# A change to a kernel

A Trainium2 kernel in raw Bass for eight cores. Each change is traced through the code before it is run; then its result is given, and at the end why.

## The inputs

From the reference program:

~~~python
kernel_name = 'mk_prb_d1_jaxref_1024_4d715f'
def setup_inputs(seed: int = 0):
    np.random.seed(seed)
    _w = jnp.asarray
    def _L0_attn_setup():
        import jax, jax.numpy as jnp
        import numpy as np
        NUM_HEADS = 16
        EPS = 1e-05
        key = jax.random.key(seed)
        ks = jax.random.split(key, 9)
        B, S, D = (2, 2048, 1024)
        s = 1.0 / np.sqrt(D)
        return {'x': jax.random.normal(ks[0], (B, S, D), dtype=jnp.float32), 'Wq': jax.random.uniform(ks[1], (D, D), jnp.float32, -s, s), 'bq': jax.random.uniform(ks[2], (D,), jnp.float32, -s, s), 'Wk': jax.random.uniform(ks[3], (D, D), jnp.float32, -s, s), 'bk': jax.random.uniform(ks[4], (D,), jnp.float32, -s, s), 'Wv': jax.random.uniform(ks[5], (D, D), jnp.float32, -s, s), 'bv': jax.random.uniform(ks[6], (D,), jnp.float32, -s, s), 'Wo': jax.random.uniform(ks[7], (D, D), jnp.float32, -s, s), 'bo': jax.random.uniform(ks[8], (D,), jnp.float32, -s, s)}
    _L0_attn_in = _L0_attn_setup()
    def _L0_ffn_setup():
        import jax, jax.numpy as jnp
        import numpy as np
        LN_EPS = 1e-12
        key = jax.random.key(seed)
        ks = jax.random.split(key, 8)
        B, S, H, I, E = (4, 2048, 1024, 4096, 8)
        sH = 1.0 / np.sqrt(H)
        sI = 1.0 / np.sqrt(I)
        return {'hidden_states': jax.random.normal(ks[0], (B, S, H), dtype=jnp.float32), 'Wr': jax.random.uniform(ks[1], (E, H), jnp.float32, -sH, sH), 'W1': jax.random.uniform(ks[2], (E, H, I), jnp.float32, -sH, sH), 'b1': jax.random.uniform(ks[3], (E, I), jnp.float32, -sH, sH), 'Wo': jax.random.uniform(ks[4], (I, H), jnp.float32, -sI, sI), 'bo': jax.random.uniform(ks[5], (H,), jnp.float32, -sI, sI), 'gamma': jnp.ones((H,), jnp.float32), 'beta': jnp.zeros((H,), jnp.float32)}
    _L0_ffn_in = _L0_ffn_setup()
    _d = {
        "L0_attn_x": _L0_attn_in["x"],
        "L0_attn_Wq": _L0_attn_in["Wq"],
        "L0_attn_bq": _L0_attn_in["bq"],
        "L0_attn_Wk": _L0_attn_in["Wk"],
        "L0_attn_bk": _L0_attn_in["bk"],
        "L0_attn_Wv": _L0_attn_in["Wv"],
        "L0_attn_bv": _L0_attn_in["bv"],
        "L0_attn_Wo": _L0_attn_in["Wo"],
        "L0_attn_bo": _L0_attn_in["bo"],
        "L0_ffn_Wr": _L0_ffn_in["Wr"],
        "L0_ffn_W1": _L0_ffn_in["W1"],
        "L0_ffn_b1": _L0_ffn_in["b1"],
        "L0_ffn_Wo": _L0_ffn_in["Wo"],
        "L0_ffn_bo": _L0_ffn_in["bo"],
        "L0_ffn_gamma": _L0_ffn_in["gamma"],
        "L0_ffn_beta": _L0_ffn_in["beta"],
    }
    _x0 = _d["L0_attn_x"]
    _d["L0_attn_x"] = jax.random.normal(jax.random.fold_in(jax.random.key(seed), 1), (4, 4096, 1024), dtype=_x0.dtype)
    del _x0
    return _d
~~~

## The kernel

This version passes the check below. Parts that the changes do not touch are left out, as marked.

~~~python
import numpy as np
import ml_dtypes
from contextlib import ExitStack
import concourse.bass as bass
import concourse.mybir as mybir
from concourse.bass_utils import run_bass_kernel_spmd
F32 = mybir.dt.float32
BF16 = mybir.dt.bfloat16
I32 = mybir.dt.int32
AF = mybir.ActivationFunctionType
ALU = mybir.AluOpType
AX = mybir.AxisListType.X
BF = ml_dtypes.bfloat16
D = 1024
S = 4096
T = 2048
NE = 8
NP = 8
CAP = 288
NSLOT = NE * CAP
NBLK = NSLOT // 128
NPASS = 8
XR = 864
HR = 768
EPS1 = 1e-5
EPS3 = 1e-12
def groups_first():
    out = []
    for k in range(4):
        out.append([("Q", k), ("K", k), ("K", 4 + k), ("V", k), ("NQ", k), ("NK", k),
                    ("V", 4 + k), ("NK", 4 + k)])
    return out
def groups_fill(g):
    out = [("Q", i) for i in range(4)] + [("K", i) for i in range(8)]
    out += [("V", 0), ("V", 1)] + [("NQ", i) for i in range(4)] + [("V", 2), ("V", 3)]
    out += [("NK", i) for i in range(4)] + [("V", 4), ("V", 5)]
    out += [("NK", i) for i in range(4, 8)] + [("V", 6), ("V", 7)]
    if g == 1:
        out.append(("RT", 0))
    return out
def n_units(kind):
    return 8 if kind in ("Q", "K", "V") else 1
def base_of(g):
    return 32 * g + (1 if g >= 2 else 0)
def index_of(g):
    seq = [x for blk in groups_first() for x in blk] if g == 0 else groups_fill(g)
    return {key: base_of(g) + i for i, key in enumerate(seq)}
def n_parts(kind):
    return {"V": 4, "RT": 2}.get(kind, 1)
def n_steps(kind):
    return {"Q": 8, "K": 8, "V": 2}.get(kind, 1)
# ... lines 52 to 56 left out
        kind = two[0][0]
# ... lines 58 to 61 left out
    def spread(rate):
        plan, at, credit = [[] for _ in range(128)], 0, 0.0
        for n in range(124):
            credit = min(credit + rate, 3.0)
            if at < len(runs) and runs[at] is None:
                at += 1
                continue
            while at < len(runs) and runs[at] and credit >= 1 and len(plan[n]) < 2:
                if plan[n] and plan[n][-1][:3] != runs[at][:3]:
                    break
                plan[n].append(runs[at])
                at += 1
                credit -= 1
        return plan, at >= len(runs) - 1
    rate = 1.0
    while not spread(rate)[1]:
        rate += 0.01
    return spread(rate)[0]
def build():
    nc = bass.Bass("TRN2", target_bir_lowering=False)
    x_h = nc.dram_tensor("xseq", [S, D], F32, kind="ExternalInput").ap()
    wq_h = nc.dram_tensor("wq_c", [NP, 128, 1024], F32, kind="ExternalInput").ap()
    wk_h = nc.dram_tensor("wk_c", [NP, 128, 1024], F32, kind="ExternalInput").ap()
    wv_h = nc.dram_tensor("wv_c", [NP, 128, 1024], F32, kind="ExternalInput").ap()
    wo_h = nc.dram_tensor("wo_c", [128, 8 * 1024], F32, kind="ExternalInput").ap()
    sm_h = nc.dram_tensor("small_c", [128, 344], F32, kind="ExternalInput").ap()
    w1_h = nc.dram_tensor("w1_c", [NE * 16, 128, 2048], F32, kind="ExternalInput").ap()
    wo2_h = nc.dram_tensor("wo2_c", [16, 128, 2048], F32, kind="ExternalInput").ap()
    bo_h = nc.dram_tensor("bo_b", [128, D], F32, kind="ExternalInput").ap()
    bo2_h = nc.dram_tensor("bo2_b", [128, D], F32, kind="ExternalInput").ap()
    ga_h = nc.dram_tensor("ga_b", [128, D], F32, kind="ExternalInput").ap()
    be_h = nc.dram_tensor("be_b", [128, D], F32, kind="ExternalInput").ap()
    y_h = nc.dram_tensor("y", [T, D], F32, kind="ExternalOutput").ap()
    xn_scr = nc.dram_tensor("xn_scr", [T, D], BF16, kind="Internal").ap()
    xb_scr = nc.dram_tensor("xb_scr", [T, D], F32, kind="Internal").ap()
    res_scr = nc.dram_tensor("res_scr", [T, D], F32, kind="Internal").ap()
    w1bf = nc.dram_tensor("w1bf", [NE * 16, 128, 2048], BF16, kind="Internal").ap()
    wo2bf = nc.dram_tensor("wo2bf", [16, 128, 2048], BF16, kind="Internal").ap()
    cf = np.zeros((128, 145), dtype=np.float32)
    cf[:, 0:128] = np.eye(128)
    cf[:, 128:136] = 8.0 - np.arange(8)
    cf[:, 136:144] = CAP * np.arange(8) - 1.0
    cf[:, 144] = np.arange(128)
    iota_c = nc.inline_tensor(np.ascontiguousarray(np.broadcast_to(np.arange(128, dtype=np.float32), (128, 128))),
                              name="iota_c").ap()
    cf_c = nc.inline_tensor(cf, name="cf_c").ap()
    cb = np.zeros((128, 384), dtype=BF)
    cb[:, 0:128] = np.eye(128)
    cb[:64, 128:192] = 1
    cb[64:, 192:256] = 1
    cb[:, 256:384] = np.triu(np.ones((128, 128)))
    cb_c = nc.inline_tensor(cb, name="cb_c").ap()
    ctx = ExitStack()
    with ctx:
        E = ctx.enter_context
        def sb(stack, name, cols, dt):
            return stack.enter_context(nc.sbuf_tensor(name, [128, cols], dt))
        constf = sb(ctx, "constf", 145, F32)
        constb = sb(ctx, "constb", 384, BF16)
        small = sb(ctx, "small", 344, F32)
        idf, w8, ecol = constf[:, 0:128], constf[:, 128:136], constf[:, 136:144]
        iota, rowid = constf[:, 0:128], constf[:, 144:145]
        idb, bones, up = constb[:, 0:128], constb[:, 128:256], constb[:, 256:384]
        wrt, b1s = small[:, 0:64], small[:, 64:320]
        bqs, bks, bvs = small[:, 320:328], small[:, 328:336], small[:, 336:344]
        epsA = sb(ctx, "epsA", 1, F32)
        epsC = sb(ctx, "epsC", 1, F32)
        bn = [sb(ctx, f"bn{j}", 12, F32) for j in range(2)]
        mv = [sb(ctx, f"mv{j}", 2, F32) for j in range(2)]
        sd = [sb(ctx, f"sd{j}", 1, F32) for j in range(2)]
        rs = [sb(ctx, f"rs{j}", 1, F32) for j in range(2)]
        nmr = [sb(ctx, f"nmr{j}", 1, F32) for j in range(2)]
        nta = sb(ctx, "nta", 1, F32)
        ntb = sb(ctx, "ntb", 1, F32)
        mx = sb(ctx, "mx", 12, F32)
        mq = sb(ctx, "mq", 1, F32)
        mk = sb(ctx, "mk", 1, F32)
        msw = sb(ctx, "msw", 1, F32)
        msi = sb(ctx, "msi", 1, I32)
        negm = [sb(ctx, f"negm{j}", 1, F32) for j in range(2)]
        srow = sb(ctx, "srow", 16, F32)
        sblk = sb(ctx, "sblk", 16, F32)
        npi = sb(ctx, "npi", 1, I32)
        idxg = sb(ctx, "idxg", NBLK, I32)
        idxs = sb(ctx, "idxs", NBLK, I32)
        st_x = ExitStack()
        xnT = sb(st_x, "xnT", 8 * S, BF16)
        st_x.close()
        wo2 = sb(ctx, "wo2", 32 * 1024, BF16)
        st_a = ExitStack()
        O_u = sb(st_a, "O_u", 16 * 1024, BF16)
        wo = sb(st_a, "wo", 8 * 1024, BF16)
        st_a.close()
        st_a = ExitStack()
        xtf = [sb(st_a, f"xtf{j}", D, F32) for j in range(2)]
        st_a.close()
        st_a = ExitStack()
        xe = [sb(st_a, f"xe{j}", D, BF16) for j in range(4)]
        xeT = sb(st_a, "xeT", 7168, BF16)
        xb = [sb(st_a, f"xb{j}", D, F32) for j in range(2)]
        rb = [sb(st_a, f"rb{j}", D, F32) for j in range(2)]
        gas = sb(st_a, "gas", D, F32)
        bes = sb(st_a, "bes", D, F32)
        st_a.close()
        st_a = ExitStack()
        oneR2 = sb(st_a, "oneR2", 2048, BF16)
        oneB2 = sb(st_a, "oneB2", 16 * 54, BF16)
        lsum2 = sb(st_a, "lsum2", 54, F32)
        ltok2 = sb(st_a, "ltok2", 18, F32)
        lout2 = sb(st_a, "lout2", 18, F32)
        st_a.close()
        E(nc.sbuf_tensor("ow_region", [128, 24 * 1024], BF16))
        st_w = ExitStack()
        stA = sb(st_w, "stA", 512, F32)
        stB = sb(st_w, "stB", 512, F32)
        sums = sb(st_w, "sums", 512, F32)
        rec = sb(st_w, "rec", 512, F32)
        ones = sb(st_w, "ones", 128, BF16)
        smask = sb(st_w, "smask", 128, F32)
        lg = sb(st_w, "lg", 128, F32)
        lm = sb(st_w, "lm", 16, F32)
        eq = sb(st_w, "eq", 128, F32)
        oh = sb(st_w, "oh", 128, BF16)
        pc = sb(st_w, "pc", 256, F32)
        cum = sb(st_w, "cum", 128, F32)
        rk = sb(st_w, "rk", 128, F32)
        rsel = sb(st_w, "rsel", 16, F32)
        dsel = sb(st_w, "dsel", 16, F32)
        cmx = sb(st_w, "cmx", 1, F32)
        cnp = sb(st_w, "cnp", 1, F32)
        st_w.close()
        st_w = ExitStack()
        sb(st_w, "upto_rec", 2048, F32)
        oneR = sb(st_w, "oneR", 2048, BF16)
        oneB = sb(st_w, "oneB", 16 * 54, BF16)
        lsum = sb(st_w, "lsum", 54, F32)
        ltok = sb(st_w, "ltok", 18, F32)
        lout = sb(st_w, "lout", 18, F32)
        st_w.close()
        w1r = [sb(ctx, f"w1r{j}", 2048, BF16) for j in range(4)]
        st_b = ExitStack()
        KT = [None, None]
        QT = [None, None]
        V = [None, None]
# ... lines 206 to 214 left out
        P = [sb(st_c, f"P{j}", 1024, BF16) for j in range(6)]
# ... lines 216 to 236 left out
        def ps(stack, name, cols, dt):
            return stack.enter_context(nc.psum_tensor(name, [128, cols], dt))
# ... lines 239 to 241 left out
        fb = [ps(pa, f"fb{j}", 512, F32) for j in range(2)]
        pa.close()
        pa = ExitStack()
        tp1 = [ps(pa, f"tp1_{j}", 1024, F32) for j in range(2)]
        pb = ps(pa, "pb", 1024, BF16)
        lgp = ps(pa, "lgp", 512, F32)
        pa.close()
        pa = ExitStack()
        yp = [ps(pa, f"yp{j}", 1024, F32) for j in range(2)]
        zp = [ps(pa, f"zp{j}", 512, F32) for j in range(2)]
        xp = [ps(pa, f"xp{j}", 1024, BF16) for j in range(2)]
        pa.close()
        def sem(name):
            return E(nc.semaphore(name))
        s_cst = sem("s_cst")
        s_bos = sem("s_bos")
        s_ms = sem("s_ms")
        s_xl = [sem(f"s_xl{j}") for j in range(4)]
        s_st = sem("s_st")
        s_sq = sem("s_sq")
        s_nm = sem("s_nm")
        s_tr = sem("s_tr")
        s_xf = sem("s_xf")
        s_xo = sem("s_xo")
        s_xp = sem("s_xp")
        s_rt = sem("s_rt")
        s_nr = sem("s_nr")
        s_xns = [sem(f"s_xns{j}") for j in range(2)]
        s_xbs = [sem(f"s_xbs{j}") for j in range(2)]
        s_w = [sem(f"s_w{j}") for j in range(2)]
        s_F = sem("s_F")
        s_E = sem("s_E")
        s_E0 = sem("s_E0")
        s_sqr = sem("s_sqr")
        s_ng = sem("s_ng")
        s_S = sem("s_S")
        s_P = sem("s_P")
        s_X = sem("s_X")
        s_H = sem("s_H")
        s_V = sem("s_V")
        s_cp = sem("s_cp")
        s_O = sem("s_O")
        s_d = sem("s_d")
        s_lg = sem("s_lg")
        s_oh = sem("s_oh")
        s_dst = sem("s_dst")
        s_io = sem("s_io")
        s_li = sem("s_li")
        s_lp = sem("s_lp")
        s_wo = sem("s_wo")
        s_w1c = [sem(f"s_w1c{j}") for j in range(4)]
# ... lines 293 to 350 left out
        def squares_upto(g, key):
            kind, i = key
            if g == 0:
                return 3 * (i % 4) + (1 if kind == "NQ" else 2 if i < 4 else 3)
            return 12 + 3 * (g - 1) + (1 if kind == "NQ" else 2 if i < 4 else 3)
        def square_slot(g, key):
            kind, i = key
            if g == 0:
                return 0 if kind == "NQ" else 1 if i < 4 else 2
            return i % 4
        def blocks_of_step(e):
            lo = (CAP * (e - 1)) // 128 if e >= 1 else 0
            return list(range(lo, CAP * e // 128)) if e >= 1 else []
        def loads_of_step(e):
            if e + 1 >= NE:
                return []
            lo = -(-CAP * (e + 1) // 128)
            return list(range(lo, -(-CAP * (e + 2) // 128)))
# ... lines 369 to 377 left out
        def sp_ffn_weights(sy):
            for k in range(NE * 16):
                if k >= 8:
                    sy.wait_ge(f_Z, 2 * (k - 8) + 2)
                sy.dma_start(out=w1r[k % 8][:, :], in_=w1bf[k]).then_inc(f_w[k % 8], 16)
        def meet(eng):
            eng.sem_inc(b_in, 1)
            eng.wait_ge(b_go, 1)
            eng.sem_inc(b_out, 1)
        @block.sync
        def _(sy):
            for i in range(32):
                row = (i // 2) * 128 + (T if i % 2 else 0)
                if i >= 4:
                    sy.wait_ge(s_nm, i - 3)
                sy.dma_start(out=xt[i % 4][:, :], in_=x_h[row:row + 128, :]).then_inc(s_xl[i % 4], 16)
            sy.wait_ge(s_tr, 32)
            sy.dma_start(out=iota, in_=iota_c[:, :]).then_inc(s_io, 16)
            sy.wait_ge(s_dst, 1)
            n = sy.value_load(npi[0:1, 0:1])
            sy.wait_ge(s_F, n_groups)
            sy.dma_start(out=bos[:, :], in_=bo_h[:, :]).then_inc(s_bos, 16)
            sy.wait_ge(s_wo2c, 16 * 16)
            for c in range(16):
                sy.wait_ge(s_P, 128 * (NP - 1) + 6 * c + 1)
                sy.dma_start(out=wo2[:, c * 2048:(c + 1) * 2048], in_=wo2bf[c]).then_inc(s_wo2, 16)
            sy.wait_ge(s_O, 32)
            sy.wait_ge(f_ix, 1)
            for j in range(4):
                sy.wait_ge(s_w1c[j], 16 * 32)
            for k in range(4):
                sy.dma_start(out=w1r[k][:, :], in_=w1bf[k]).then_inc(f_w[k], 16)
            for tt in range(16):
                sy.wait_ge(s_oa, tt + 1)
                grp = 0 if tt < 5 else 1 if tt < 12 else 2
                sy.dma_start(out=res_scr[tt * 128:(tt + 1) * 128, :], in_=rt[tt][:, :]).then_inc(s_rs[grp], 16)
                if tt == 8:
                    sy.wait_ge(s_rs[0], 16 * 5)
                    for k in range(4, 8):
                        sy.dma_start(out=w1r[k][:, :], in_=w1bf[k]).then_inc(f_w[k], 16)
                    sy.dma_start(out=bo2s[:, :], in_=bo2_h[:, :]).then_inc(s_gb, 16)
            sy.wait_ge(s_op, 16)
            sy.dma_start(out=gas[:, :], in_=ga_h[:, :]).then_inc(s_gb, 16)
            sy.dma_start(out=bes[:, :], in_=be_h[:, :]).then_inc(s_gb, 16)
            for k in range(8, NE * 16):
                sy.wait_ge(f_Z, 2 * (k - 8) + 2)
                sy.dma_start(out=w1r[k % 8][:, :], in_=w1bf[k]).then_inc(f_w[k % 8], 16)
            with sy.If(n > 1):
                with sy.Fori(1, n) as _p:
                    meet(sy)
                    sp_ffn_weights(sy)
        def gp_gather_xe(ge, b):
            if b >= 4:
                ge.wait_ge(f_T, b - 3)
            ge.indirect_dma_start(
                out=xe[b % 4][:, :], out_offset=None, in_=xn_scr[:, :],
                in_offset=bass.IndirectOffsetOnAxis(idxg[:, b:b + 1], 0)).then_inc(f_g[b % 4], 16)
# ... lines 435 to 446 left out
        def gp_beta(ge, b):
            ge.wait_ge(f_xb[b % 2], 16 * (b // 2 + 1))
            ge.tensor_tensor(out=xb[b % 2][:, :], in0=xb[b % 2][:, :], in1=bo2s[:, :],
                             op=ALU.add).then_inc(f_b2, 1)
            ge.wait_ge(f_rb[b % 2], 16 * (b // 2 + 1))
            ge.wait_ge(f_xg[b % 2], 16 * (b // 2 + 1))
            ge.tensor_tensor(out=rb[b % 2][:, :], in0=rb[b % 2][:, :], in1=xg[b % 2][:, :],
                             op=ALU.add).then_inc(f_xa, 1)
            ge.wait_ge(f_xa, b + 1)
            ge.tensor_tensor(out=rb[b % 2][:, :], in0=rb[b % 2][:, :], in1=bes[:, :],
                             op=ALU.add).then_inc(f_be, 1)
        def gp_scatter(ge, b):
            ge.wait_ge(f_o, b + 1)
            ge.indirect_dma_start(
                out=y_h[:, :], out_offset=bass.IndirectOffsetOnAxis(idxs[:, b:b + 1], 0),
                in_=xb[b % 2][:, :], in_offset=None,
                bounds_check=T - 1, oob_is_err=False).then_inc(f_sc[b % 2], 16)
# ... lines 464 to 489 left out
        def _(ge):
            def load_w(g):
                ge.dma_start(out=wqkv[g % 2][:, 0:1024], in_=wq_h[g]).then_inc(s_w[g % 2], 16)
                ge.dma_start(out=wqkv[g % 2][:, 1024:2048], in_=wk_h[g]).then_inc(s_w[g % 2], 16)
                ge.dma_start(out=wqkv[g % 2][:, 2048:3072], in_=wv_h[g]).then_inc(s_w[g % 2], 16)
# ... lines 495 to 508 left out
            def cast_w1(k):
                if k >= 4:
                    ge.wait_ge(s_w1c[k % 4], 16 * (k // 4))
                ge.dma_start(out=w1bf[k], in_=w1_h[k]).then_inc(s_w1c[k % 4], 16)
            for g in range(NP):
# ... lines 514 to 516 left out
                for c in range(18):
# ... lines 518 to 523 left out
                    if g == 2 and c % 4 == 3:
                        if c == 3:
                            ge.wait_ge(s_xbs[0], 16 * 8)
                            ge.wait_ge(s_xbs[1], 16 * 8)
                            ge.wait_ge(s_rt, 16)
                        lo = 2048 * (c // 4)
                        ge.dma_start(out=wo[:, lo:lo + 2048], in_=wo_h[:, lo:lo + 2048]).then_inc(s_wo, 16)
# ... lines 531 to 535 left out
            for b in range(4):
                gp_gather_xe(ge, b)
            gp_ffn(ge, True)
            with ge.If(n > 1):
                with ge.Fori(1, n) as _p:
# ... lines 541 to 557 left out
        def te_block_in(te, b):
            te.wait_ge(f_g[b % 4], 16 * (b // 4 + 1))
            if b >= 2:
                te.wait_ge(f_X, b - 1)
            for kc in range(8):
                ins = te.transpose(xp[b % 2][:, kc * 128:(kc + 1) * 128],
                                   xe[b % 4][:, kc * 128:(kc + 1) * 128], idb[:, :])
            ins.then_inc(f_T, 1)
        def te_hidden(te, e, ic):
# ... lines 567 to 574 left out
            lo = (e * CAP) % XR
            for kc in range(8):
                ins = te.matmul(zp[z % 2][:, 0:CAP],
                                w1r[k % 8][:, kc * 256 + (ic % 2) * 128:kc * 256 + (ic % 2 + 1) * 128],
                                xeT[:, kc * XR + lo:kc * XR + lo + CAP],
                                start=(kc == 0), stop=(kc == 7))
            ins.then_inc(f_Z, 1)
        def te_out(te, b, ic):
# ... lines 583 to 618 left out
        def _(te):
            def unit(key, u):
# ... lines 621 to 634 left out
                elif kind == "V":
                    j = u // 2
                    for kc in range((u % 2) * 4, (u % 2) * 4 + 4):
                        tok = (4 * i + j) * 128
                        ins = te.matmul(bank[:, j * 128:(j + 1) * 128],
                                        xnT[:, kc * S + tok:kc * S + tok + 128],
                                        w[:, 2048 + kc * 128:2048 + (kc + 1) * 128],
                                        start=(kc == 0), stop=(kc == 7))
                else:
                    te.wait_ge(s_sqr, squares_upto(0, key))
                    sl = square_slot(0, key)
                    ins = te.matmul(bank[:, :], bones[:, :], sqq[:, sl * 512:(sl + 1) * 512],
                                    start=True, stop=True)
                if u == n_units(kind) - 1:
                    ins.then_inc(s_F, 1)
# ... lines 650 to 666 left out
                        r1 = r0 + 64
                        if kind in ("Q", "K"):
                            off = (0 if kind == "Q" else 1024) + u * 128
                            ins = te.matmul(fb[b][:, :], w[r0:r1, off:off + 128],
                                            xnT[r0:r1, u * S + i * 512:u * S + (i + 1) * 512],
                                            start=(phase == 0 and u == 0), stop=(phase == 1 and last))
                        elif kind == "V":
                            tok = (4 * i + part) * 128
                            ins = te.matmul(fb[b][:, part * 128:(part + 1) * 128],
                                            xnT[r0:r1, k * S + tok:k * S + tok + 128],
                                            w[r0:r1, 2048 + k * 128:2048 + (k + 1) * 128],
                                            start=(phase == 0 and k == 0), stop=(phase == 1 and k == 7))
                        elif kind == "RT":
                            m = ones if part else up
                            ins = te.matmul(fb[b][:, part * 128:(part + 1) * 128], m[r0:r1, :], oh[r0:r1, :],
                                            start=(phase == 0), stop=(phase == 1))
                        else:
                            sl = square_slot(g, (kind, i))
                            ins = te.matmul(fb[b][:, :], bones[r0:r1, :], sqq[r0:r1, sl * 512:(sl + 1) * 512],
                                            start=(phase == 0), stop=(phase == 1))
                        if last and phase == 1 and part == n_parts(kind) - 1 and (kind != "V" or k == 7):
                            ins.then_inc(s_F, 1)
                if last and phase == 0:
                    ins.then_inc(s_H, 1)
                    halves[0] += 1
            te.wait_ge(s_cst, 16 * 3)
            first = groups_first()
            for i in range(36):
                a = i - 1
                if 0 <= a < 32:
                    te.wait_ge(s_nm, a + 1)
                    t = a // 2
                    if a % 2 == 0:
                        if t >= 2:
                            te.wait_ge(s_xf, t - 1)
                        for kc in range(8):
                            ins = te.transpose(tp1[t % 2][:, kc * 128:(kc + 1) * 128],
                                               xnf[t % 2][:, kc * 128:(kc + 1) * 128], idf[:, :])
                    else:
                        if t >= 1:
                            te.wait_ge(s_xp, t)
                        for kc in range(8):
                            ins = te.transpose(pb[:, kc * 128:(kc + 1) * 128],
                                               xnb[t % 2][:, kc * 128:(kc + 1) * 128], idb[:, :])
                    ins.then_inc(s_tr, 1)
                r = i - 3
                if 0 <= r < 32 and r % 2 == 0:
                    t = r // 2
                    te.wait_ge(s_xf, t + 1)
                    for kc in range(8):
                        ins = te.matmul(lgp[:, t * 8:(t + 1) * 8],
                                        xtf[t % 2][:, kc * 128:(kc + 1) * 128],
                                        wrt[:, kc * 8:(kc + 1) * 8], start=(kc == 0), stop=(kc == 7))
                    ins.then_inc(s_rt, 1)
                if i >= 10:
                    k = (i - 10) // 8
                    if k < 3:
                        todo = first[k][(i - 10) % 8:(i - 10) % 8 + 1]
                        at_first = (i - 10) % 8 == 0
                    else:
                        todo = first[3] if i == 35 else []
                        at_first = i == 35
                    if at_first:
                        te.wait_ge(s_w[0], 48)
                        te.wait_ge(s_xo, 4 * k + 4)
                        te.wait_ge(s_xp, 4 * k + 4)
                    for key in todo:
                        for u in range(n_units(key[0])):
                            unit(key, u)
            seen = [-1]
            def copied(f):
                if f > seen[0]:
                    if f in out_ve:
                        te.wait_ge(s_E, out_ve[f])
                    else:
                        te.wait_ge(s_E0, out_se[f])
                    seen[0] = f
            def scores(n):
                g, r = divmod(n, 128)
# ... lines 746 to 750 left out
                for h in range(2):
                    ins = te.matmul(sc[n % 2][:, h * 512:(h + 1) * 512],
                                    KT[g % 2][h * 64:(h + 1) * 64, c * 128:(c + 1) * 128],
                                    QT[g % 2][h * 64:(h + 1) * 64, qt * 512:(qt + 1) * 512],
                                    start=True, stop=True)
                ins.then_inc(s_S, 1)
            def values(n, rows, h, x):
                c = n % 32
                lo = rows * 64
                first = rows == 0 if h == x else rows == 1
                return te.matmul(acc[h][:, :],
                                 V[(n // 128) % 2][lo:lo + 64, c * 192 + h * 64:c * 192 + h * 64 + 128],
                                 P[n % 6][lo:lo + 64, h * 512:(h + 1) * 512],
                                 start=(c == 0 and first), stop=(c == 31 and not first))
# ... lines 765 to 779 left out
            for p in range(513):
# ... lines 781 to 790 left out
                if a >= 0:
                    te.wait_ge(s_P, a + 2)
                    copied(idx[a // 128][("V", (a % 32) // 4)])
                    if a == 0:
                        te.wait_ge(s_lg, 1)
                    if a % 32 == 0 and a > 0:
                        for two, part, phase, u in plan[0]:
# ... lines 798 to 838 left out
            te.wait_ge(s_wo2, 16 * 16)
            te_ffn(te, True)
            with te.If(n > 1):
                with te.Fori(1, n) as _p:
# ... lines 843 to 851 left out
        def se_block_in(se, b):
            se.wait_ge(f_T, b + 1)
            view = xeT[:, 0:8 * XR].rearrange("p (k r) -> p k r", r=XR)
            src = xp[b % 2][:, :].rearrange("p (k r) -> p k r", r=128)
            lo = (b * 128) % XR
            n = min(128, XR - lo)
            if n < 128:
                se.activation(out=view[:, :, 0:128 - n], in_=src[:, :, n:128], func=AF.Copy)
            se.activation(out=view[:, :, lo:lo + n], in_=src[:, :, 0:n], func=AF.Copy).then_inc(f_X, 1)
        def se_gelu(se, e, ic):
            z = e * 32 + ic
            se.wait_ge(f_Z, z + 1)
            lo = (e * CAP) % HR
            n = min(CAP, HR - lo)
            bias = b1s[:, ic * 8 + e:ic * 8 + e + 1]
            if n < CAP:
                se.activation(out=hT[:, ic * HR:ic * HR + CAP - n], in_=zp[z % 2][:, n:CAP],
                              func=AF.Gelu, bias=bias)
            se.activation(out=hT[:, ic * HR + lo:ic * HR + lo + n], in_=zp[z % 2][:, 0:n],
                          func=AF.Gelu, bias=bias).then_inc(f_G, 1)
        def se_ffn(se, first):
            for e in range(NE):
                ins_b = loads_of_step(e)
                for ic in range(32):
                    if first and e == 0 and ic == 0:
                        se.wait_ge(s_rs[0], 16 * 5)
                        se.wait_ge(s_rs[1], 16 * 7)
                    if first and e == 0 and ic == 13:
                        se.wait_ge(s_rs[2], 16 * 4)
                    se_gelu(se, e, ic)
                    if ic % 8 == 4 and ic // 8 >= 1 and ic // 8 - 1 < len(ins_b):
                        se_block_in(se, ins_b[ic // 8 - 1])
            for k in range(3):
                j = (NBLK - 3 + k) % 2
                se.wait_ge(f_vs, k + 1)
                se.activation(out=sd[j][:, :], in_=mv[j][:, 1:2], func=AF.Sqrt,
                              bias=epsC[:, :]).then_inc(f_sq, 1)
        @block.scalar
        def _(se):
            for dst, src in [(constf, cf_c), (constb, cb_c), (small, sm_h)]:
                se.dma_start(out=dst[:, :], in_=src[:, :]).then_inc(s_cst, 16)
            xview = xnT[:, :].rearrange("p (k r) -> p k r", r=S)
            first = groups_first()
            def project(key):
                kind, i = key
                if kind not in ("Q", "K"):
                    return
                f = idx[0][key]
                dst, bias = (QT[0], bqs[:, 0:1]) if kind == "Q" else (KT[0], bks[:, 0:1])
                slot = 0 if kind == "Q" else 1 if i < 4 else 2
                se.wait_ge(s_F, f + 1)
                if i % 4 >= 1:
                    se.wait_ge(s_F, idx[0][{0: ("NQ", i - 1), 1: ("NK", i - 1), 2: ("NK", i - 1)}[slot]] + 1)
                se.activation(out=sqq[:, slot * 512:(slot + 1) * 512], in_=fb[f % 2][:, :],
                              func=AF.Square, bias=bias).then_inc(s_sqr, 1)
                se.activation(out=dst[:, i * 512:(i + 1) * 512], in_=fb[f % 2][:, :],
                              func=AF.Identity, bias=bias).then_inc(s_E0, 1)
            for i in range(36):
                a = i - 1
                if 0 <= a < 32:
                    t = a // 2
                    se.wait_ge(s_nr, a + 1)
                    if t >= 2:
                        se.wait_ge(s_tr, a - 3)
                        if a % 2 == 0:
                            se.wait_ge(s_xns[t % 2], 16 * (t // 2))
                            se.wait_ge(s_xbs[t % 2], 16 * (t // 2))
                    dst = xnf[t % 2] if a % 2 == 0 else xnb[t % 2]
                    se.activation(out=dst[:, :], in_=xt[a % 4][:, :], func=AF.Identity,
                                  bias=nmr[a % 2][:, :], scale=rs[a % 2][:, :]).then_inc(s_nm, 1)
                if i < 32:
# ... lines 923 to 953 left out
            def o_apply(tt):
                se.wait_ge(s_or, tt + 1)
                se.activation(out=rt[tt][:, :], in_=rt[tt][:, :], func=AF.Identity,
                              bias=nmr[tt % 2][:, :], scale=rs[tt % 2][:, :]).then_inc(s_oa, 1)
# ... lines 958 to 970 left out
            n = se.value_load(npi[0:1, 0:1])
            se_ffn(se, True)
            with se.If(n > 1):
                with se.Fori(1, n) as _p:
# ... lines 975 to 978 left out
        def ve_onehot(ve, link, R, B):
            for tt in range(16):
                ve.tensor_scalar(out=R[:, tt * 128:(tt + 1) * 128], in0=iota, scalar1=srow[:, tt:tt + 1],
                                 scalar2=None, op0=ALU.is_equal)
            b4 = B[:, :].rearrange("p (t k b) -> p t k b", k=3, b=NBLK)
            link(ve.tensor_tensor(out=b4[:, :, 0, :], in0=sblk[:, :].unsqueeze(2).to_broadcast([128, 16, NBLK]),
                                  in1=iota[:, 0:NBLK].unsqueeze(1).to_broadcast([128, 16, NBLK]),
                                  op=ALU.is_equal))
            ve.tensor_scalar(out=b4[:, :, 1, :], in0=b4[:, :, 0, :], scalar1=rowid, scalar2=None, op0=ALU.mult)
            return ve.tensor_tensor(out=b4[:, :, 2, :], in0=b4[:, :, 0, :],
                                    in1=iota[:, 0:16].unsqueeze(2).to_broadcast([128, 16, NBLK]), op=ALU.mult)
        def ve_lists(ve, link, total, tok, out):
            link(ve.scalar_tensor_tensor(out=tok[:, :], in0=total[:, 36:54], scalar=128.0, in1=total[:, 18:36],
                                         op0=ALU.mult, op1=ALU.add))
            link(ve.scalar_tensor_tensor(out=out[:, :], in0=total[:, 0:18], scalar=-float(T), in1=tok[:, :],
                                         op0=ALU.mult, op1=ALU.add))
            link(ve.tensor_scalar(out=idxs[:, :], in0=out[:, :], scalar1=float(T), scalar2=None, op0=ALU.add))
            ve.tensor_copy(out=idxg[:, :], in_=tok[:, :]).then_inc(f_ix, 1)
# ... lines 997 to 1039 left out
        def _(ve):
            chain = [0]
            def link(ins):
                ins.then_inc(s_d, 1)
                chain[0] += 1
                ve.wait_ge(s_d, chain[0])
            def copy_out(g, key):
# ... lines 1047 to 1050 left out
                if kind == "Q":
                    ve.tensor_scalar(out=QT[g % 2][:, i * 512:(i + 1) * 512], in0=bank[:, :],
                                     scalar1=bqs[:, g:g + 1], scalar2=None, op0=ALU.add).then_inc(s_E, 1)
                elif kind == "K":
                    ve.tensor_scalar(out=KT[g % 2][:, i * 512:(i + 1) * 512], in0=bank[:, :],
                                     scalar1=bks[:, g:g + 1], scalar2=None, op0=ALU.add).then_inc(s_E, 1)
                elif kind == "V":
                    ve.tensor_copy(
# ... lines 1059 to 1061 left out
                elif kind == "RT":
                    ve.tensor_copy(out=pc[:, :], in_=bank[:, 0:256]).then_inc(s_E, 1)
                else:
                    col = i if kind == "NQ" else 4 + i
                    ve.reduce_max(out=mx[:, col:col + 1], in_=bank[:, :], axis=AX).then_inc(s_E, 1)
            def square(src, lo, hi, slot):
                ve.tensor_tensor(out=sqq[:, slot * 512:slot * 512 + hi - lo], in0=src[:, lo:hi],
                                 in1=src[:, lo:hi], op=ALU.mult).then_inc(s_sqr, 1)
            def bound(g):
                f = max(idx[g][("NK", 7)], idx[g][("NQ", 3)])
                ve.wait_ge(s_E, out_ve[f])
                ve.reduce_max(out=mq[:, :], in_=mx[:, 0:4], axis=AX)
                link(ve.reduce_max(out=mk[:, :], in_=mx[:, 4:12], axis=AX))
                link(ve.tensor_tensor(out=mq[:, :], in0=mq[:, :], in1=mk[:, :], op=ALU.mult))
                ve.tensor_copy(out=msw[0:64, :], in_=mq[64:128, :])
                link(ve.tensor_copy(out=msw[64:128, :], in_=mq[0:64, :]))
                link(ve.tensor_tensor(out=mq[:, :], in0=mq[:, :], in1=msw[:, :], op=ALU.max))
                link(ve.tensor_scalar(out=msi[:, :], in0=mq[:, :].bitcast(I32), scalar1=0.5,
                                      scalar2=532487669.0, op0=ALU.mult, op1=ALU.add))
                if g >= 2:
                    ve.wait_ge(s_P, 128 * (g - 1))
                ve.tensor_scalar(out=negm[g % 2][:, :], in0=msi[:, :].bitcast(F32), scalar1=-0.13125,
                                 scalar2=None, op0=ALU.mult).then_inc(s_ng, 1)
            ve.memset(epsA[:, :], EPS1)
            ve.memset(epsC[:, :], EPS3)
            ve.wait_ge(s_cst, 16 * 3)
            first = groups_first()
            def prologue(key):
                if key[0] not in ("Q", "K"):
                    copy_out(0, key)
            for i in range(36):
                a = i - 1
                if 0 <= a < 32:
                    ve.wait_ge(s_sq, a + 1)
                    if a >= 2:
                        ve.wait_ge(s_nm, a - 1)
                    link(ve.reciprocal(out=rs[a % 2][:, :], in_=sd[a % 2][:, :]))
                    ve.scalar_tensor_tensor(out=nmr[a % 2][:, :], in0=mv[a % 2][:, 0:1], scalar=-1.0,
                                            in1=rs[a % 2][:, :], op0=ALU.mult,
                                            op1=ALU.mult).then_inc(s_nr, 1)
                if i < 32:
                    ve.wait_ge(s_xl[i % 4], 16 * (i // 4 + 1))
                    if i >= 2:
                        ve.wait_ge(s_nr, i - 1)
                    ve.bn_stats(out=bn[i % 2][:, 0:6], in_=xt[i % 4][:, 0:512])
                    link(ve.bn_stats(out=bn[i % 2][:, 6:12], in_=xt[i % 4][:, 512:1024]))
                    ve.bn_aggr(out=mv[i % 2][:, :],
                               in_=bn[i % 2][:, :].rearrange("p (c s) -> p c s", s=6)).then_inc(s_st, 1)
                a = i - 2
                if 0 <= a < 32 and a % 2 == 0:
                    t = a // 2
                    ve.wait_ge(s_tr, a + 1)
                    if t >= 2:
                        ve.wait_ge(s_rt, t - 1)
                        ve.wait_ge(s_xo, t - 1)
                    ve.tensor_copy(out=xtf[t % 2][:, :], in_=tp1[t % 2][:, :]).then_inc(s_xf, 1)
                if 11 <= i < 35:
                    prologue(first[(i - 11) // 8][(i - 11) % 8])
            ve.wait_ge(s_rt, 16)
            ve.tensor_copy(out=lg[:, :], in_=lgp[:, 0:128]).then_inc(s_lg, 1)
            for key in first[3]:
                prologue(key)
                if key == ("NK", 7):
                    bound(0)
            def choose():
                v3 = lg[:, :].rearrange("p (t e) -> p t e", e=8)
                e3 = eq[:, :].rearrange("p (t e) -> p t e", e=8)
                ve.wait_ge(s_lg, 1)
                link(ve.tensor_reduce(out=lm[:, :], in_=v3, axis=AX, op=ALU.max))
                link(ve.tensor_tensor(out=e3, in0=v3, in1=lm[:, :].unsqueeze(2).to_broadcast([128, 16, 8]),
                                      op=ALU.is_equal))
                link(ve.tensor_tensor(out=e3, in0=e3, in1=w8[:, :].unsqueeze(1).to_broadcast([128, 16, 8]),
                                      op=ALU.mult))
                link(ve.tensor_reduce(out=lm[:, :], in_=e3, axis=AX, op=ALU.max))
                ve.tensor_tensor(out=oh[:, :].rearrange("p (e t) -> p t e", t=16), in0=e3,
                                 in1=lm[:, :].unsqueeze(2).to_broadcast([128, 16, 8]),
                                 op=ALU.is_equal).then_inc(s_oh, 1)
            def slots():
                f = idx[1][("RT", 0)]
                ve.wait_ge(s_E, out_ve[f])
                ve.wait_ge(s_ms, 4)
                ve.wait_ge(s_oh, 1)
                r3 = rk[:, :].rearrange("p (e t) -> p e t", t=16)
                rv = rk[:, :].rearrange("p (e t) -> p t e", t=16)
                link(ve.tensor_tensor_scan(out=cum[:, :], data0=smask[:, :], data1=pc[:, 128:256],
# ... lines 1147 to 1176 left out
            def drain(q):
                ve.wait_ge(s_V, 16 * (q + 1))
                if q >= 1:
                    ve.wait_ge(s_O, q)
                ve.tensor_copy(out=stA[:, :], in_=acc[0][:, :]).then_inc(s_cp, 1)
                ve.tensor_copy(out=stB[:, :], in_=acc[1][:, :]).then_inc(s_cp, 1)
            def divide(q, step):
                g, qt = divmod(q, 4)
                if step == 0:
                    ve.wait_ge(s_cp, 2 * q + 2)
                    ve.tensor_copy(out=sums[0:64, :], in_=stA[64:128, :])
                    link(ve.tensor_copy(out=sums[64:128, :], in_=stB[0:64, :]))
                elif step <= 4:
                    lo = (step - 1) * 128
                    link(ve.reciprocal(out=rec[:, lo:lo + 128], in_=sums[:, lo:lo + 128]))
                elif step == 5:
                    ve.tensor_tensor(out=stA[0:64, :], in0=stA[0:64, :], in1=rec[0:64, :], op=ALU.mult)
                    link(ve.tensor_tensor(out=stB[64:128, :], in0=stB[64:128, :], in1=rec[64:128, :],
                                          op=ALU.mult))
                else:
                    view = O_u[:, :].rearrange("p (t g c) -> p t g c", g=8, c=128)
                    ve.tensor_scalar(out=view[0:64, 4 * qt:4 * qt + 4, g, :],
                                     in0=stA[0:64, :].rearrange("p (t c) -> p t c", c=128),
                                     scalar1=bvs[0:64, g:g + 1], scalar2=None, op0=ALU.add)
                    ve.tensor_scalar(out=view[64:128, 4 * qt:4 * qt + 4, g, :],
                                     in0=stB[64:128, :].rearrange("p (t c) -> p t c", c=128),
                                     scalar1=bvs[64:128, g:g + 1], scalar2=None,
                                     op0=ALU.add).then_inc(s_O, 1)
            steps_at = {3: 0, 6: 1, 9: 2, 12: 3, 15: 4, 18: 5, 20: 6}
# ... lines 1206 to 1243 left out
            def o_add(tt):
                ve.wait_ge(s_op, tt + 1)
                ve.tensor_tensor(out=rt[tt][:, :], in0=yp[tt % 2][:, :], in1=bos[:, :],
                                 op=ALU.add).then_inc(s_ob, 1)
            def o_scale(tt):
                ve.wait_ge(s_osq, tt + 1)
                if tt >= 2:
                    ve.wait_ge(s_oa, tt - 1)
                link(ve.reciprocal(out=rs[tt % 2][:, :], in_=sd[tt % 2][:, :]))
                ve.scalar_tensor_tensor(out=nmr[tt % 2][:, :], in0=mv[tt % 2][:, 0:1], scalar=-1.0,
                                        in1=rs[tt % 2][:, :], op0=ALU.mult, op1=ALU.mult).then_inc(s_or, 1)
# ... lines 1255 to 1290 left out
_NC_CACHE = {}
def _get_nc():
    if "nc" not in _NC_CACHE:
        _NC_CACHE["nc"] = build()
    return _NC_CACHE["nc"]
def kernel(L0_attn_x, L0_attn_Wq, L0_attn_bq, L0_attn_Wk, L0_attn_bk,
           L0_attn_Wv, L0_attn_bv, L0_attn_Wo, L0_attn_bo,
           L0_ffn_Wr, L0_ffn_W1, L0_ffn_b1, L0_ffn_Wo, L0_ffn_bo,
           L0_ffn_gamma, L0_ffn_beta):
    f = np.asarray
    x = np.ascontiguousarray(f(L0_attn_x, dtype=np.float32))
    Wq = f(L0_attn_Wq, dtype=np.float32)
    Wk = f(L0_attn_Wk, dtype=np.float32)
    Wv = f(L0_attn_Wv, dtype=np.float32)
    Wo = f(L0_attn_Wo, dtype=np.float32)
    Wr = f(L0_ffn_Wr, dtype=np.float32)
    W1 = f(L0_ffn_W1, dtype=np.float32)
    Wo2 = f(L0_ffn_Wo, dtype=np.float32)
    def qkv_lay(W):
        return np.ascontiguousarray(
            W.reshape(8, 128, 8, 128).transpose(2, 1, 0, 3).reshape(8, 128, 1024))
    def per_partition(b):
        return np.ascontiguousarray(f(b, dtype=np.float32).reshape(8, 128).T)
    def rows(b):
        return np.ascontiguousarray(np.broadcast_to(f(b, dtype=np.float32).reshape(1, D), (128, D)))
    wo_c = np.ascontiguousarray(
        Wo.reshape(8, 128, 1024).transpose(1, 0, 2).reshape(128, 8192))
    wrt_c = np.ascontiguousarray(
        Wr.T.reshape(8, 128, 8).transpose(1, 0, 2).reshape(128, 64))
    w1_c = np.ascontiguousarray(
        W1.reshape(8, 8, 128, 16, 256).transpose(0, 3, 2, 1, 4).reshape(128, 128, 2048))
    wo2_c = np.ascontiguousarray(
        Wo2.reshape(16, 2, 128, 1024).transpose(0, 2, 1, 3).reshape(16, 128, 2048))
    b1_t = np.ascontiguousarray(
        f(L0_ffn_b1, dtype=np.float32).T.reshape(32, 128, 8).transpose(1, 0, 2).reshape(128, 256))
    small_c = np.ascontiguousarray(np.concatenate(
        [wrt_c, b1_t, per_partition(L0_attn_bq), per_partition(L0_attn_bk),
         per_partition(L0_attn_bv)], axis=1))
    shared = dict(wq_c=qkv_lay(Wq), wk_c=qkv_lay(Wk), wv_c=qkv_lay(Wv), wo_c=wo_c,
                  w1_c=w1_c, wo2_c=wo2_c, small_c=small_c,
                  bo_b=rows(L0_attn_bo), bo2_b=rows(L0_ffn_bo), ga_b=rows(L0_ffn_gamma),
                  be_b=rows(L0_ffn_beta))
    in_maps = []
    for c in range(8):
        b, half = divmod(c, 2)
        own = x[b, half * 2048:(half + 1) * 2048]
        par = x[b, (1 - half) * 2048:(2 - half) * 2048]
        m = dict(shared)
        m["xseq"] = np.ascontiguousarray(np.concatenate([own, par], axis=0))
        in_maps.append(m)
    nc = _get_nc()
    res = run_bass_kernel_spmd(nc, in_maps, core_ids=list(range(8)))
    out = np.empty((4, 4096, 1024), dtype=np.float32)
    for c in range(8):
        b, half = divmod(c, 2)
        out[b, half * 2048:(half + 1) * 2048] = res.results[c]["y"]
    return out
if __name__ == "__main__":
    nc = build()
    print("build ok")
~~~

## The check

Each version is built for the chip and then run in the instruction-level simulator with its race detector on. The run must end, and the outputs must be finite and agree with the reference within bounds. A version can fail by a data race, a semaphore race, a deadlock, NaN or inf, wrong values, a read of memory that it has not written, or a refusal by the build. The simulator fills memory that was never written with NaN and refuses most reads of bytes that still belong to an earlier tile. The race detector takes semaphore waits and drains, with what follows from them, as order. Queue order serves between TensorE's matmuls and transposes, except in the row-tile case below; on another engine it does not order a compute instruction's write after an earlier compute instruction's read, whatever the distance. It also counts as data races, when nothing orders them, two engines on one PSUM bank and 32-partition quadrant, reads included; two matmuls from different row tiles of one tiling mode into one bank and quadrant; and two Pool instructions in which different Q7 cores both read or both write the same 16 partitions, the cores being counted from each operand's start partition. A wait on an engine's compute instruction covers its earlier compute instructions. Most reads of SBUF or PSUM bytes last written under another tensor's name are refused, padding included.

## Change 1, to the kernel above

~~~diff
--- before.py
+++ after.py
@@ -84,7 +84,7 @@
     wk_h = nc.dram_tensor("wk_c", [NP, 128, 1024], F32, kind="ExternalInput").ap()
     wv_h = nc.dram_tensor("wv_c", [NP, 128, 1024], F32, kind="ExternalInput").ap()
     wo_h = nc.dram_tensor("wo_c", [128, 8 * 1024], F32, kind="ExternalInput").ap()
-    sm_h = nc.dram_tensor("small_c", [128, 344], F32, kind="ExternalInput").ap()
+    sm_h = nc.dram_tensor("small_c", [128, 536], F32, kind="ExternalInput").ap()
     w1_h = nc.dram_tensor("w1_c", [NE * 16, 128, 2048], F32, kind="ExternalInput").ap()
     wo2_h = nc.dram_tensor("wo2_c", [16, 128, 2048], F32, kind="ExternalInput").ap()
     bo_h = nc.dram_tensor("bo_b", [128, D], F32, kind="ExternalInput").ap()
@@ -97,11 +97,13 @@
     res_scr = nc.dram_tensor("res_scr", [T, D], F32, kind="Internal").ap()
     w1bf = nc.dram_tensor("w1bf", [NE * 16, 128, 2048], BF16, kind="Internal").ap()
     wo2bf = nc.dram_tensor("wo2bf", [16, 128, 2048], BF16, kind="Internal").ap()
-    cf = np.zeros((128, 145), dtype=np.float32)
+    cf = np.zeros((128, 153), dtype=np.float32)
     cf[:, 0:128] = np.eye(128)
     cf[:, 128:136] = 8.0 - np.arange(8)
     cf[:, 136:144] = CAP * np.arange(8) - 1.0
     cf[:, 144] = np.arange(128)
+    for e in range(8):
+        cf[e::32, 145 + e] = 1.0
     iota_c = nc.inline_tensor(np.ascontiguousarray(np.broadcast_to(np.arange(128, dtype=np.float32), (128, 128))),
                               name="iota_c").ap()
     cf_c = nc.inline_tensor(cf, name="cf_c").ap()
@@ -116,14 +118,15 @@
         E = ctx.enter_context
         def sb(stack, name, cols, dt):
             return stack.enter_context(nc.sbuf_tensor(name, [128, cols], dt))
-        constf = sb(ctx, "constf", 145, F32)
+        constf = sb(ctx, "constf", 153, F32)
         constb = sb(ctx, "constb", 384, BF16)
-        small = sb(ctx, "small", 344, F32)
+        small = sb(ctx, "small", 536, F32)
         idf, w8, ecol = constf[:, 0:128], constf[:, 128:136], constf[:, 136:144]
         iota, rowid = constf[:, 0:128], constf[:, 144:145]
         idb, bones, up = constb[:, 0:128], constb[:, 128:256], constb[:, 256:384]
-        wrt, b1s = small[:, 0:64], small[:, 64:320]
-        bqs, bks, bvs = small[:, 320:328], small[:, 328:336], small[:, 336:344]
+        four = constf[:, 145:153]
+        wrt, b1s = small[:, 0:256], small[:, 256:512]
+        bqs, bks, bvs = small[:, 512:520], small[:, 520:528], small[:, 528:536]
         epsA = sb(ctx, "epsA", 1, F32)
         epsC = sb(ctx, "epsC", 1, F32)
         bn = [sb(ctx, f"bn{j}", 12, F32) for j in range(2)]
@@ -174,6 +177,7 @@
         st_w = ExitStack()
         stA = sb(st_w, "stA", 512, F32)
         stB = sb(st_w, "stB", 512, F32)
+        lsb = [stA[:, j * 128:(j + 1) * 128] for j in range(2)]
         sums = sb(st_w, "sums", 512, F32)
         rec = sb(st_w, "rec", 512, F32)
         ones = sb(st_w, "ones", 128, BF16)
@@ -264,6 +268,8 @@
         s_xf = sem("s_xf")
         s_xo = sem("s_xo")
         s_xp = sem("s_xp")
+        s_rp = sem("s_rp")
+        s_rc = sem("s_rc")
         s_rt = sem("s_rt")
         s_nr = sem("s_nr")
         s_xns = [sem(f"s_xns{j}") for j in range(2)]
@@ -713,11 +719,20 @@
                 if 0 <= r < 32 and r % 2 == 0:
                     t = r // 2
                     te.wait_ge(s_xf, t + 1)
+                    if t >= 2:
+                        te.wait_ge(s_rc, t - 1)
                     for kc in range(8):
-                        ins = te.matmul(lgp[:, t * 8:(t + 1) * 8],
+                        q = kc % 4
+                        ins = te.matmul(lgp[32 * q:32 * q + 32, (t % 2) * 128:(t % 2 + 1) * 128],
+                                        wrt[:, kc * 32:(kc + 1) * 32],
                                         xtf[t % 2][:, kc * 128:(kc + 1) * 128],
-                                        wrt[:, kc * 8:(kc + 1) * 8], start=(kc == 0), stop=(kc == 7))
-                    ins.then_inc(s_rt, 1)
+                                        start=(kc < 4), stop=(kc >= 4))
+                    ins.then_inc(s_rp, 1)
+                if 2 <= r <= 32 and r % 2 == 0:
+                    t = r // 2 - 1
+                    te.wait_ge(s_rc, t + 1)
+                    te.matmul(lgp[:, 256 + t * 8:256 + (t + 1) * 8], lsb[t % 2], four,
+                              start=True, stop=True).then_inc(s_rt, 1)
                 if i >= 10:
                     k = (i - 10) // 8
                     if k < 3:
@@ -1112,13 +1127,21 @@
                     t = a // 2
                     ve.wait_ge(s_tr, a + 1)
                     if t >= 2:
-                        ve.wait_ge(s_rt, t - 1)
+                        ve.wait_ge(s_rp, t - 1)
                         ve.wait_ge(s_xo, t - 1)
                     ve.tensor_copy(out=xtf[t % 2][:, :], in_=tp1[t % 2][:, :]).then_inc(s_xf, 1)
+                a = i - 4
+                if 0 <= a < 32 and a % 2 == 0:
+                    t = a // 2
+                    ve.wait_ge(s_rp, t + 1)
+                    if t >= 2:
+                        ve.wait_ge(s_rt, t - 1)
+                    ve.tensor_copy(out=lsb[t % 2],
+                                   in_=lgp[:, (t % 2) * 128:(t % 2 + 1) * 128]).then_inc(s_rc, 1)
                 if 11 <= i < 35:
                     prologue(first[(i - 11) // 8][(i - 11) % 8])
             ve.wait_ge(s_rt, 16)
-            ve.tensor_copy(out=lg[:, :], in_=lgp[:, 0:128]).then_inc(s_lg, 1)
+            ve.tensor_copy(out=lg[:, :], in_=lgp[:, 256:384]).then_inc(s_lg, 1)
             for key in first[3]:
                 prologue(key)
                 if key == ("NK", 7):
@@ -1315,8 +1338,9 @@
         return np.ascontiguousarray(np.broadcast_to(f(b, dtype=np.float32).reshape(1, D), (128, D)))
     wo_c = np.ascontiguousarray(
         Wo.reshape(8, 128, 1024).transpose(1, 0, 2).reshape(128, 8192))
-    wrt_c = np.ascontiguousarray(
-        Wr.T.reshape(8, 128, 8).transpose(1, 0, 2).reshape(128, 64))
+    wrt_c = np.zeros((128, 8, 32), dtype=np.float32)
+    wrt_c[:, :, 0:8] = Wr.T.reshape(8, 128, 8).transpose(1, 0, 2)
+    wrt_c = wrt_c.reshape(128, 256)
     w1_c = np.ascontiguousarray(
         W1.reshape(8, 8, 128, 16, 256).transpose(0, 3, 2, 1, 4).reshape(128, 128, 2048))
     wo2_c = np.ascontiguousarray(
~~~

### Trace

1. The diff, hunk by hunk.
- `small_c` goes from 344 to 536 columns. `cf` and `constf` go from 145 to 153, with `cf[e::32, 145 + e] = 1.0`.
- The views are re-cut: `four` is 145:153, `wrt` 0:256, `b1s` 256:512, and the biases 512:536.
- `lsb` is two 128-column slices of `stA`. `s_rp` and `s_rc` are new semaphores.
- TensorE: the router matmuls become four column tiles in `lgp` columns 0:256, followed by a combining matmul into columns 256:384.
- VectorE: the `xtf` reuse wait becomes `s_rp`, a copy `lgp` -> `lsb` is added, and `lg` is read from 256:384.
- Host: `wrt_c` is padded to 32 columns per chunk.

2. Layout and values. `wrt_c` holds 8 chunks of 32 columns, 256 in all, then `b1_t` 256 and three biases of 8: 536. Every view matches. In the partial, the stationary operand is `wrt[:, kc*32:(kc+1)*32]`, [128, 32], and the moving one is `xtf`, [128, 128]. The output is 32 partitions by 128 tokens at 32q, with columns 8 to 31 of each chunk zero. The combine computes, for token m and expert n, the sum over p of `lsb[p,m] * four[p,n]`. `four` has ones at p = n, n+32, n+64 and n+96, so all four partial sums are added. Values are right.

3. Accumulation bits. For quadrant q the pair is kc=q (`start=(kc < 4)` true) and kc=q+4 (start false, `stop` true). Each start clears bits over the bank in its own quadrant only, so kc=1's start leaves quadrant 0 alone. The combine is one matmul with start and stop, and comes after a complete partial pair, so no open sum loses its bits. Earlier logits keep their data, since only bits are cleared. The tiles differ by column and all use the full rows, so the row-tile rule is not touched.

4. Operand legality and names. Outputs start at partitions 0, 32, 64 and 96 with M=32. VectorE reads one PSUM fp32 input and writes SBUF fp32. `lsb` is written under the name `stA` by the copy before the combine reads it after `s_rc`. The next printed writer of `stA` is `drain(0)`, after `s_V`, hence after all combines in TensorE order. Closed by `ve.wait_ge(s_V, 16 * (q + 1))`.

5. Space. Growth is 32 + 768 = 800 bytes per partition. Printed residents are `xnT`/`wo2` 65536, `ow_region` 49152, `w1r` 16384 and `P` 12288. Inferred from indexing are KT, QT and V pairs 49152, `wqkv` 12288 and `sqq` 4096. Together that is 208896. The constants and small tiles sum to about 3224 before and 4024 after, giving 212920 against about 208 KiB. That is close to the limit even without padding. With each tensor rounded up to 32 bytes, it would exceed the limit. The lines with these allocations are left out and the raw allocator's rounding is not stated, so this stays an open risk rather than a finding.

6. Reuse of `xtf`. The copy for t waits `s_rp` >= t-1, meaning partials 0..t-2 are complete. The combine does not read `xtf`. Slot t%2 was last read by partial t-2, and `s_xo` still covers the other reader. Sound.

7. Reuse of `lsb` and of the column halves. Copy t waits `s_rt` >= t-1, so combine t-2, the last reader of slot t%2, is done. Partial t waits `s_rc` >= t-1, so copy t-2 has read its half. Byte for byte this is ordered. But `lgp` is 512 fp32, exactly one 2 KiB bank, and both the copies and the combine span all four quadrants. Order is therefore needed per bank, not per half. The Trainium skill's PSUM page says a TensorE write and a VectorE read in one bank and quadrant collide even at disjoint columns.

8. Is copy t ordered before partial t+1? First trip, t=0: partial 1 is at TensorE i=5 and waits `s_xf` >= 2, with no `s_rc` wait because its t is below 2. Copy 0 is at VectorE i=4, issued after the `xtf` copy that raises `s_xf` to 2. That wait alone leaves it open. However, TensorE at i=5 first waits `s_nm` >= 5. ScalarE's fifth `s_nm` needs `s_nr` >= 5, from VectorE i=5, which is later than copy 0. A wait on an engine's compute instruction covers its earlier compute instructions, so this one is ordered. In general the wait is `s_nm` >= 2t+5, which exists while 2t+4 < 32.

9. The tail, t=14. Partial 15 is at TensorE i=33, where a=32, so no `s_nm` wait is made. It waits `s_xf` >= 16 and `s_rc` >= 14, the latter covering copies 0..13. VectorE at i=32 issues `xtf` copy 15 (`s_xf` = 16), then copy 14. Nothing printed makes partial 15 wait for copy 14. The unit at TensorE i=32 has partly hidden waits, so this pair rests partly on an unseen line.

10. Combine t against copy t+1. Take t=0. TensorE at i=5 issues partial 1 (`s_rp` becomes 2), then waits `s_rc` >= 1 and issues combine 0, which writes columns 256:264 on all 128 partitions. VectorE at i=6 has a=2, t=1: `ve.wait_ge(s_rp, t + 1)` is 2, and the `s_rt` wait is skipped because `if t >= 2` is false. Copy 1 then reads columns 128:256 on all partitions. Partial 1 is issued before combine 0, so `s_rp` = 2 says nothing about the combine.

11. Could another wait cover combine 0? VectorE's `xtf` copy at i=6 waits `s_tr` >= 5, raised by transposes issued before partial 1 in TensorE i=5. The `s_sq` and `s_nm` waits at i=6 follow ScalarE work on normalised rows. `s_nm` >= 4 is all that VectorE asks, and for it ScalarE needs no later TensorE step. No prologue unit exists before i=10. In the other direction, combine 0 waits only `s_rc` >= 1, which is copy 0. The pair is unordered both ways.

12. Middle trip, t=5: copy 6 at VectorE i=16 waits `s_rp` >= 7 and `s_rt` >= 5, meaning combines 0..4. Combine 5 sits right behind partial 6 at TensorE i=15 and is not covered. A VectorE prologue item at i=15 concerns the unit of TensorE i=14, also earlier. Last trip, t=14: combine 14 at i=33 and copy 15 at VectorE i=34 have only `s_rt` >= 14, combines 0..13. VectorE's prologue at i=33 concerns the unit of i=32. The same gap is present on every trip.

13. The final read of `lgp` 256:384 follows `ve.wait_ge(s_rt, 16)`, which covers all combines and, by TensorE order, all partials. No cycle appears: combine t needs copy t, which needs partial t and combine t-2, all issued earlier.

14. Weighing. The values and byte reuse hold. The missing bank order between combine 0 and copy 1 is structural, occurs first and recurs, and the combine starts just as copy 1 is released. The tail pair at t=14 comes later. A refusal over SBUF space would precede it, but cannot be established from the printed lines. The forecast is a data race on the `lgp` bank between the TensorE combine and the VectorE copy.

Verdict before the run: it fails with a data race (chance of passing: 4 in 100).

### Result

The version was refused by the build.

~~~text
AssertionError: ran out of SBUF while allocating tensor P5 (dt.bfloat16[128, 1024]); need 2048B, have 1312B (base=228032, top=229344)
  line 1365, in kernel: nc = _get_nc()
  line 1317, in _get_nc: _NC_CACHE["nc"] = build()
  line 219, in build: P = [sb(st_c, f"P{j}", 1024, BF16) for j in range(6)]
  line 120, in sb: return stack.enter_context(nc.sbuf_tensor(name, [128, cols], dt))
~~~

## Trying a fix

The allocator says `P5` needs 2048 bytes per partition and 229344 - 228032 = 1312 remain: 736 are missing. The permanent `small` grew from 344 to 536 fp32 columns, 768 bytes, and `constf` by 8 columns, 32 bytes. Without those 800 bytes `P5` had 64 to spare; the padded `wrt` in `small` set the refusal off. Step 5 left space open, against another limit. A repair must free 736 bytes. Only the router matmuls read `wrt`, so its 1024 bytes can sit behind `xtf`, under `O_u`, which is first written after the prologue. It then needs its own load and wait. Steps 10 to 12 and 9 also name bank pairs left open: combine t against copy t+1, and copy 14 against partial 15. Both waits are tightened.

~~~diff
--- before.py
+++ after.py
@@ -121,11 +121,11 @@
         constf = sb(ctx, "constf", 153, F32)
         constb = sb(ctx, "constb", 384, BF16)
-        small = sb(ctx, "small", 536, F32)
+        small = sb(ctx, "small", 280, F32)
         idf, w8, ecol = constf[:, 0:128], constf[:, 128:136], constf[:, 136:144]
         iota, rowid = constf[:, 0:128], constf[:, 144:145]
         idb, bones, up = constb[:, 0:128], constb[:, 128:256], constb[:, 256:384]
         four = constf[:, 145:153]
-        wrt, b1s = small[:, 0:256], small[:, 256:512]
-        bqs, bks, bvs = small[:, 512:520], small[:, 520:528], small[:, 528:536]
+        b1s = small[:, 0:256]
+        bqs, bks, bvs = small[:, 256:264], small[:, 264:272], small[:, 272:280]
         epsA = sb(ctx, "epsA", 1, F32)
         epsC = sb(ctx, "epsC", 1, F32)
@@ -158,4 +158,5 @@
         st_a = ExitStack()
         xtf = [sb(st_a, f"xtf{j}", D, F32) for j in range(2)]
+        wrt = sb(st_a, "wrt", 256, F32)
         st_a.close()
         st_a = ExitStack()
@@ -271,4 +272,5 @@
         s_rp = sem("s_rp")
         s_rc = sem("s_rc")
+        s_wr = sem("s_wr")
         s_rt = sem("s_rt")
         s_nr = sem("s_nr")
@@ -697,4 +699,5 @@
                     halves[0] += 1
             te.wait_ge(s_cst, 16 * 3)
+            te.wait_ge(s_wr, 16)
             first = groups_first()
             for i in range(36):
@@ -720,6 +723,6 @@
                     t = r // 2
                     te.wait_ge(s_xf, t + 1)
-                    if t >= 2:
-                        te.wait_ge(s_rc, t - 1)
+                    if t >= 1:
+                        te.wait_ge(s_rc, t)
                     for kc in range(8):
                         q = kc % 4
@@ -904,6 +907,7 @@
         @block.scalar
         def _(se):
-            for dst, src in [(constf, cf_c), (constb, cb_c), (small, sm_h)]:
+            for dst, src in [(constf, cf_c), (constb, cb_c), (small, sm_h[:, 256:536])]:
                 se.dma_start(out=dst[:, :], in_=src[:, :]).then_inc(s_cst, 16)
+            se.dma_start(out=wrt[:, :], in_=sm_h[:, 0:256]).then_inc(s_wr, 16)
             xview = xnT[:, :].rearrange("p (k r) -> p k r", r=S)
             first = groups_first()
@@ -1135,6 +1139,6 @@
                     t = a // 2
                     ve.wait_ge(s_rp, t + 1)
-                    if t >= 2:
-                        ve.wait_ge(s_rt, t - 1)
+                    if t >= 1:
+                        ve.wait_ge(s_rt, t)
                     ve.tensor_copy(out=lsb[t % 2],
                                    in_=lgp[:, (t % 2) * 128:(t % 2 + 1) * 128]).then_inc(s_rc, 1)
~~~

`small` shrinks by 1024 bytes against the 736 missing, so `P5` fits. On the `lgp` bank the order becomes partial t, combine t-1, copy t, partial t+1, with each change of engine waited for. Every wait looks back to an earlier trip, so no cycle is seen. Risks: one more semaphore, a left-out reader of `small` or of the bytes behind `xtf`, and column-tiled fp32 matmuls, which are untried in this kernel. Chance of passing: 82 in 100.

The patched version passed the check.

The run confirms that the build now fits and that the check finds no fault in the new order; the patched version was not run on a chip. The patch cures the refusal. No run tested the tightened `s_rc` and `s_rt` waits alone, so the bank race stays unproven. The two halves of `lgp` lie in one bank, so the engines may not work on them at the same time. By step 8, copy t-1 already came before partial t on every trip but the last. The new `s_rc` wait adds that order only there, and the new `s_rt` wait keeps combine t-1 apart from copy t.

## Why change 1 failed

The rule is the allocator's: tensors open at the same time must fit together in a partition, while tensors of closed stacks share bytes. `small` and `constf` stay open to the end, so their growth moves everything allocated after them. Before the change a slack of 64 bytes protected `P5`; the growth in `constf` alone would have fitted in it.

On a chip. The build refuses this version, so no program exists and nothing reaches a chip.

On a chip. The build refuses this version, so no program exists and nothing reaches a chip.

The trace in hindsight. Step 5 reached the place and dropped it. It found 212920 against about 208 KiB, wrote that with 32-byte rounding "it would exceed the limit", and then left it as "an open risk rather than a finding". The rounding was never added up. Step 14 repeated that a refusal "cannot be established from the printed lines" and forecast a data race, but the build refused the version before any race could be looked for.

Rounding the printed small tensors to 32 bytes gives 4672 instead of 4024, so the step's own large items bring the total to 213568, which is over its limit. The earlier kernel comes to 212768 on the same basis and fits. That difference pointed at the refusal. The rounding and the sizes of the left-out tensors are inferences; the message is only consistent with them.

The bank race of steps 10 to 12 is well argued, but the refused version never ran, so no run showed it. The patched version orders the pair: copy t waits for `s_rt` >= t, which covers combine t-1. Partial t waits for `s_rc` >= t, which closes step 9's tail pair too.

To carry over. When a change widens tensors that are open where the SBUF total peaks, as those that live for the whole kernel always are, and the total lands within a few hundred bytes of the limit, add it up for both versions, with and without rounding. Weigh a refusal by the build before any race.
